# Start-up reordering of the attention pipeline: a second PSUM bank for the early projections, first-norm work moved between ScalarE and VectorE, and later statistics deferred

A Trainium2 kernel in raw Bass, reviewed for correctness before it was run.

## The reference

~~~python
import numpy as np
import jax
import jax.numpy as jnp
def _softmax(x, axis=-1):
    return jax.nn.softmax(x, axis=axis)
def _gelu(x):
    return jax.nn.gelu(x, approximate=True)
def _silu(x):
    return jax.nn.silu(x)
def _sigmoid(x):
    return jax.nn.sigmoid(x)
def _layernorm(x, axis=-1, eps=1e-05):
    m = jnp.mean(x, axis=axis, keepdims=True)
    v = jnp.var(x, axis=axis, keepdims=True)
    return (x - m) / jnp.sqrt(v + eps)
def _scatter_add(tgt, idx, src, axis=0):
    return tgt.at[idx].add(src)
def _segment_sum(src, seg, n):
    return jax.ops.segment_sum(src, seg, n)
kernel_name = 'mk_seq_preln_d1_jaxref_r8_c82277'
def setup_inputs(seed: int=0):
    np.random.seed(seed)
    _w = jnp.asarray
    def _L0_attn_setup():
        import jax, jax.numpy as jnp
        import numpy as np
        D_ATT_IN = 128
        NUM_HEADS = 16
        D_Q = 64
        D_V = 64
        D_MODEL = 128
        def _trunc_normal(key, shape, std):
            return jax.random.truncated_normal(key, -3.0, 3.0, shape, dtype=jnp.float32) * std
        key = jax.random.key(seed)
        k_x, k_q, k_k, k_v, k_o = jax.random.split(key, 5)
        def init_w(k, out_f, in_f):
            s = np.sqrt(2.0 / (in_f + out_f))
            return _trunc_normal(k, (out_f, in_f), s)
        return {'in_features': jax.random.normal(k_x, (4, 256, D_ATT_IN), dtype=jnp.float32), 'w_q': init_w(k_q, NUM_HEADS * D_Q, D_ATT_IN), 'w_k': init_w(k_k, NUM_HEADS * D_Q, D_ATT_IN), 'w_v': init_w(k_v, NUM_HEADS * D_V, D_ATT_IN), 'w_o': init_w(k_o, D_MODEL, NUM_HEADS * D_V)}
    _L0_attn_in = _L0_attn_setup()
    def _L0_ffn_setup():
        import jax, jax.numpy as jnp
        import numpy as np
        E, K, D, H = (8, 2, 128, 256)
        B, S = (1, 128)
        def _grouped_swiglu(x_sorted, counts, w1, w2, w3):
            if hasattr(jax.lax, 'ragged_dot'):
                gs = counts.astype(jnp.int32)
                h = jax.nn.silu(jax.lax.ragged_dot(x_sorted, w1, gs)) * jax.lax.ragged_dot(x_sorted, w3, gs)
                return jax.lax.ragged_dot(h, w2, gs)
            pos = jnp.arange(x_sorted.shape[0])
            eid = jnp.searchsorted(jnp.cumsum(counts), pos, side='right')
            out = jnp.zeros((x_sorted.shape[0], w2.shape[-1]), x_sorted.dtype)
            for e in range(w1.shape[0]):
                xm = jnp.where((eid == e)[:, None], x_sorted, 0.0)
                he = jax.nn.silu(xm @ w1[e]) * (xm @ w3[e])
                out = out + he @ w2[e]
            return out
        key = jax.random.key(seed)
        k0, k1, k2, k3, k4 = jax.random.split(key, 5)
        sD = 1.0 / np.sqrt(D)
        sH = 1.0 / np.sqrt(H)
        return {'hidden_states': jax.random.normal(k0, (B, S, D), jnp.float32), 'gate_w': jax.random.normal(k1, (E, D), jnp.float32) * sD, 'w1': jax.random.normal(k2, (E, D, H), jnp.float32) * sD, 'w2': jax.random.normal(k3, (E, H, D), jnp.float32) * sH, 'w3': jax.random.normal(k4, (E, D, H), jnp.float32) * sD}
    _L0_ffn_in = _L0_ffn_setup()
    _d = {'L0_attn_in_features': _L0_attn_in['in_features'], 'L0_attn_w_q': _L0_attn_in['w_q'], 'L0_attn_w_k': _L0_attn_in['w_k'], 'L0_attn_w_v': _L0_attn_in['w_v'], 'L0_attn_w_o': _L0_attn_in['w_o'], 'L0_ffn_gate_w': _L0_ffn_in['gate_w'], 'L0_ffn_w1': _L0_ffn_in['w1'], 'L0_ffn_w2': _L0_ffn_in['w2'], 'L0_ffn_w3': _L0_ffn_in['w3']}
    _x0 = _d['L0_attn_in_features']
    _d['L0_attn_in_features'] = jax.random.normal(jax.random.fold_in(jax.random.key(seed), 1), (4, 1024, 128), dtype=_x0.dtype)
    del _x0
    return _d
def reference(L0_attn_in_features, L0_attn_w_q, L0_attn_w_k, L0_attn_w_v, L0_attn_w_o, L0_ffn_gate_w, L0_ffn_w1, L0_ffn_w2, L0_ffn_w3):
    def _L0_attn_ref(in_features, w_q, w_k, w_v, w_o):
        import jax, jax.numpy as jnp
        import numpy as np
        D_ATT_IN = 128
        NUM_HEADS = 16
        D_Q = 64
        D_V = 64
        D_MODEL = 128
        def _trunc_normal(key, shape, std):
            return jax.random.truncated_normal(key, -3.0, 3.0, shape, dtype=jnp.float32) * std
        q = jnp.einsum('oi,bsi->bso', w_q, in_features)
        k = jnp.einsum('oi,bsi->bso', w_k, in_features)
        v = jnp.einsum('oi,bsi->bso', w_v, in_features)
        s = in_features.shape[-2]
        scores = jnp.einsum('bqd,bkd->bqk', q, k) / jnp.sqrt(jnp.asarray(k.shape[-1], q.dtype))
        causal = jnp.tril(jnp.ones((s, s), dtype=bool))
        scores = jnp.where(causal[None, :, :], scores, -jnp.inf)
        att = jax.nn.softmax(scores, axis=-1)
        ctx = jnp.einsum('bqk,bkd->bqd', att, v)
        return jnp.einsum('oi,bsi->bso', w_o, ctx)
    def _L0_ffn_ref(hidden_states, gate_w, w1, w2, w3):
        import jax, jax.numpy as jnp
        import numpy as np
        E, K, D, H = (8, 2, 128, 256)
        B, S = (1, 128)
        def _grouped_swiglu(x_sorted, counts, w1, w2, w3):
            if hasattr(jax.lax, 'ragged_dot'):
                gs = counts.astype(jnp.int32)
                h = jax.nn.silu(jax.lax.ragged_dot(x_sorted, w1, gs)) * jax.lax.ragged_dot(x_sorted, w3, gs)
                return jax.lax.ragged_dot(h, w2, gs)
            pos = jnp.arange(x_sorted.shape[0])
            eid = jnp.searchsorted(jnp.cumsum(counts), pos, side='right')
            out = jnp.zeros((x_sorted.shape[0], w2.shape[-1]), x_sorted.dtype)
            for e in range(w1.shape[0]):
                xm = jnp.where((eid == e)[:, None], x_sorted, 0.0)
                he = jax.nn.silu(xm @ w1[e]) * (xm @ w3[e])
                out = out + he @ w2[e]
            return out
        x = hidden_states.reshape(-1, D)
        N = x.shape[0]
        scores = jax.nn.softmax(x @ gate_w.T, axis=-1)
        top_scores, sel = jax.lax.top_k(scores, K)
        sel_flat = sel.T.reshape(-1)
        scores_flat = top_scores.T.reshape(-1)
        order = jnp.argsort(sel_flat, stable=True)
        tok_sorted = order % N
        scores_sorted = scores_flat[order]
        counts = jnp.bincount(sel_flat, length=E)
        x_sorted = x[tok_sorted]
        y = _grouped_swiglu(x_sorted, counts, w1, w2, w3)
        weighted = y * scores_sorted[:, None]
        out = jnp.zeros((N, D), x.dtype).at[tok_sorted].add(weighted)
        return out.reshape(hidden_states.shape)
    x = L0_attn_in_features
    x = x + _L0_attn_ref(_layernorm(x, axis=-1), L0_attn_w_q, L0_attn_w_k, L0_attn_w_v, L0_attn_w_o)
    x = x + _L0_ffn_ref(_layernorm(x, axis=-1), L0_ffn_gate_w, L0_ffn_w1, L0_ffn_w2, L0_ffn_w3)
    return x
_drawn_inputs = setup_inputs
def setup_inputs(seed=0):
    import zlib
    import numpy as np
    out = dict(_drawn_inputs(seed))
    spreads = {}
    factors = {}
    for name, (base, spread) in spreads.items():
        noise = np.random.default_rng([zlib.crc32(name.encode()), seed]).standard_normal(out[name].shape)
        drawn = base * np.exp(spread * noise) if base else spread * noise
        out[name] = jnp.asarray(drawn.astype(out[name].dtype))
    for name, factor in factors.items():
        out[name] = (out[name] * factor).astype(out[name].dtype)
    return out
~~~

## The kernel before

This version passed the check below.

Parts that the change does not touch are left out, as marked.

~~~python
from contextlib import ExitStack
import numpy as np
import concourse.bass as bass
from concourse import mybir
P = 128
B, S, D = 4, 1024, 128
E, H, K = 8, 256, 2
F_ATT = 1024
EPS = 1e-5
N_TOK = B * S
QT = S // P
N_TILES = B * QT
HALF_QT = QT // 2
ORDER = list(range(HALF_QT))
for _b in range(B):
    for _i in range(HALF_QT):
        late = [_b * QT + HALF_QT + _i]
        early = [(_b + 1) * QT + _i] if _b + 1 < B else []
        ORDER += late + early
assert sorted(ORDER) == list(range(N_TILES))
FC = F_ATT // P
GROUPS = [(a, 4) for a in range(0, N_TILES, 4)]
MOST = max(n for _, n in GROUPS)
NG = len(GROUPS)
ROWS_RING = 16
DMAS = (4, 5)
GROUPS_OF = {a + n: gr for gr, (a, n) in enumerate(GROUPS) for n in range(GROUPS[gr][1])}
ROW = D + 4
VG = D + E
COL_DEST, COL_W = D, D + 1
STRETCH = N_TOK + P
LANES = 8
OUT_LANES = 2 * LANES
MOST_TILES = (K * N_TOK + E * (P - 1)) // P
NT = MOST_TILES
LISTED = -(-NT // LANES) * LANES
SPARE = LISTED - K * N_TOK // P
HALF = 4
ROWS_HALF = K * P * sum(n for _, n in GROUPS[:HALF + 1])
NT0 = (ROWS_HALF - E * (P - 1)) // P // LANES * LANES
NEAR = 16
FAR, LATER = 6, 64
LEVELS = (HALF, FAR, len(GROUPS) - 1)
SEG = len(LEVELS) * E
# ... lines 45 to 47 left out
N_PARTS = 5
REST_AT = [8, 9, 10, 12, 14, 16, 18]
M0 = NT0 // LANES
XS_ROWS = E * STRETCH + SPARE * P
YB_ROWS = K * N_TOK + (E + SPARE) * P
MASK = -3.0e38
IN_RANGE = "counts add up to K * N_TOK, and the expert number of a list entry is clamped to E - 1"
WIDE = H // P * D
SET = 2 * H
LIST0 = 4
RING, AHEAD = 4, 3
LEAD, LAG = 4, 3
FIN = 4
SOW_LAG = 5
BY_PE = 7
STORED = NT - BY_PE
NF = N_TILES // FIN
ZF = 4
CHUNKS = [(0, 2), (4, 4), (6, 4), (12, 4), (14, 4), (20, 4), (22, 4), (28, 2)]
N_EARLY, N_LATER = 5, 7
FETCH_AT = [66, 67, 68, 69, 70]
ADD_AT = [59, 61, 62, 64, 65]
def pieces(c):
    a, apart = CHUNKS[c]
    return [(a, FIN)] if apart == 2 and c < NF - 1 else [(a, 2), (a + apart, 2)]
assert all(sorted(ORDER[c * FIN:(c + 1) * FIN]) == [n + i for n, z in pieces(c) for i in range(z)] for c in range(NF))
XT_LEAD, TV_LEAD, S_LEAD = 3, 2, 1
STAT1_GROUP, STAT1_EARLY = 4, 12
WARM, WARM_ON = 5, 8
NORM1_LEAD = 4
PV_LAG, X1_LAG, NORM2_LAG = 1, 2, 3
ROUTE_LAG, RANK_LAG, WEIGH_LAG = 2, 3, 4
def build(nc, x, w_q, w_k, w_v, w_o, gate_w, w1, w2, w3, out):
    f32, bf16 = mybir.dt.float32, mybir.dt.bfloat16
    i32, u32 = mybir.dt.int32, mybir.dt.uint32
    ALU, ACT, AX = mybir.AluOpType, mybir.ActivationFunctionType, mybir.AxisListType
    ds = bass.ds
    xs = nc.dram_tensor("expert_rows", (XS_ROWS, ROW), f32, kind="Internal").ap()
    yb = nc.dram_tensor("choice_rows", (YB_ROWS, D), f32, kind="Internal").ap()
    ctx = ExitStack()
    with ctx:
        def sb(name, shape, dt=f32):
            return ctx.enter_context(nc.sbuf_tensor(name, shape, dt))
        def pb(name):
            return ctx.enter_context(nc.psum_tensor(name, [P, 512], f32))
        def sem(name):
            return ctx.enter_context(nc.semaphore(name))
        X = sb("X", [P, N_TILES, VG])
        W = sb("W", [P, E * SET])
        We = W[:, :].rearrange("p (e c) -> p e c", e=E)
        Wt = sb("Wt", [P, RING, SET])
        w2_sb = sb("w2_sb", [P, E * WIDE])
        A_sb, M_sb = sb("A_sb", [P, P]), sb("M_sb", [P, VG + E])
        gw_sb, gwc = sb("gw_sb", [E, D]), sb("gwc", [E, D])
        gsum, gmean = sb("gsum", [E, 1]), sb("gmean", [E, 1])
        sd1 = sb("sd1", [P, N_TILES])
        identf, identb = sb("identf", [P, P]), sb("identb", [P, P], bf16)
        maskb = sb("maskb", [P, P], bf16)
        before = sb("before", [P, P], bf16)
        onesb = sb("onesb", [P, P], bf16)
        halves = sb("halves", [P, STAT1_GROUP])
        iota8 = sb("iota8", [P, E])
        stretch0, stretchb = sb("stretch0", [1, E]), sb("stretchb", [1, 1, E], bf16)
        dests = sb("dests", [P, N_TILES, K])
        xn = sb("xn", [P, 4, D])
        XX = sb("XX", [P, N_TILES, P])
        TL = sb("TL", [P, N_TILES, P + VG])
        first = N_TILES * (P + VG) - 4 * F_ATT
        TLf = TL[:, :, :].rearrange("p t c -> p (t c)")
        wq_sb, wk_sb, wo_sb, wv_sb = (TLf[:, first + n * F_ATT:first + (n + 1) * F_ATT] for n in range(4))
        wq_sb, wk_sb, wv_sb = (w.rearrange("p (c d) -> p c d", c=FC) for w in (wq_sb, wk_sb, wv_sb))
        Pr = sb("Pr", [P, 2, S])
        PT = sb("PT", [P, 2, S])
        woT = PT[:, 0, 0:FC * P].rearrange("p (c q) -> p c q", c=FC)
        MT = PT[:, 1, 0:P]
# ... lines 123 to 136 left out
        NL = len(LEVELS)
# ... lines 138 to 157 left out
        pS = [ctx.enter_context(nc.psum_tensor(f"scores{i}", [P, 1024], f32)) for i in range(2)]
# ... lines 159 to 194 left out
        N_DESTS = 2 + (NF - 2) // 2
        N_CONST, N_PADS, M_TILES = 6, 12 + K * N_DESTS, LISTED // LANES
        ov = out.rearrange("b (i p) d -> p (b i) d", p=P)
        def is_tile(u):
            return 0 <= u < N_TILES
        def blocks(u):
            return token_tile(u) % QT + 1
        def first_key(u):
            return token_tile(u) // QT * QT
        def chunks(u):
            return sum(-(-blocks(v) // 4) for v in range(u))
        def token_tile(u):
            return ORDER[u]
        def group_at(s, lag):
            return next((gr for gr, (a, n) in enumerate(GROUPS) if a + n - 1 + lag == s), None)
        def wait(eng, semaphore, count):
            if count > 0:
                eng.wait_ge(semaphore, count)
        def has_xx(s):
            return is_tile(s + XT_LEAD)
        def has_tl(s):
            return is_tile(s + TV_LEAD)
        def n_xx(s):
            return sum(has_xx(z) for z in range(-XT_LEAD, s + 1))
        def n_tl(s):
            return sum(has_tl(z) for z in range(-TV_LEAD, s + 1))
        def wide(u):
            return blocks(u) > HALF_QT
        pX = pS[1][:, 512:]
        assert not any(wide(u) and u % 2 for u in range(N_TILES - XT_LEAD))
        RANKS = pM[:, 0:(MOST + 1) * E]
        LAST_SLOT = N_TILES - 1 + LANES
        LAST_WIDE = N_TILES - HALF_QT
        assert RANK_LAG <= LANES
        assert LATER == STORED and BY_PE <= len(pick) and FIN * P == 512
        LAST = NF - 1
        yv = yb[0:K * N_TOK, :].rearrange("(k c p i) d -> p k c i d", k=K, c=NF, i=FIN)
        def weighed(u):
            return (pO if u < N_TILES - 1 else pT[1])[:, 0:VG]
        PAIR = [0, 1, 7, 0, 1, 7, 6, 0]
        LAST_TURN = NT - LEAD
        ACC = [bank[7], bank[6]]
        def pair_bank(t):
            if t < LANES:
                return PAIR[t]
            return PAIR[LANES - RING + t % RING] if t < LAST_TURN else (t - LAST_TURN) % 2
        def pair_before(t):
            return next((n for n in range(t - 1, -1, -1) if pair_bank(n) == pair_bank(t)), None)
        assert pair_bank(LAST_TURN - 1) == 6 and pair_bank(LAST_TURN - 2) == 7 and LAST_TURN + 2 == STORED + SOW_LAG
        assert all(pair_before(t) == t - RING for t in range(LANES, LAST_TURN + 1))
        block = ctx.enter_context(nc.Block())
        @block.sync
        def _(sp):
            xv = x.rearrange("b (i p) d -> p b i d", p=P)
            Xv = X[:, :, 0:D].rearrange("p (b i) d -> p b i d", b=B)
            sp.dma_start(wo_sb, w_o).then_inc(wo_in, 16)
# ... lines 251 to 254 left out
            for c, arrived in ((0, wqk_lo_in), (FC // 2, wqk_hi_in)):
                sp.dma_start(wq_sb[:, c:c + FC // 2, :], wqv[:, c:c + FC // 2, :]).then_inc(arrived, 16)
                sp.dma_start(wk_sb[:, c:c + FC // 2, :], wkv[:, c:c + FC // 2, :]).then_inc(arrived, 16)
            for i, arrived in ((0, x_next), (H2, x_mid)):
                for b, j in ((0, HALF_QT + i), (1, i)):
                    sp.dma_start(Xv[:, b, j:j + H2, :], xv[:, b, j:j + H2, :]).then_inc(arrived, 16)
# ... lines 261 to 302 left out
            def fetch(c):
                wait(sp, sum1, c - ZF + 1)
                for k in range(K):
                    sp.dma_start(yf[:, c % ZF, k, :, :], yv[:, k, c, :, :]).then_inc(yf_in[c % ZF], 16)
# ... lines 307 to 331 left out
        def _(pool):
# ... lines 333 to 337 left out
            def rstd_1(u0):
                t = slice(u0, u0 + STAT1_GROUP)
                pool.wait_ge(ve1_rdy, u0 // STAT1_GROUP + 1)
                nc.gpsimd.tensor_tensor(rstd1[:, t], ve1[:, t], halves[:, :], ALU.pow).then_inc(rstd1_rdy, 1)
            def rstd_2(u):
# ... lines 343 to 361 left out
            def routing_constants():
                for k in range(K):
                    D_ = dests[:, :, k].bitcast(u32)
# ... lines 365 to 373 left out
                nc.gpsimd.iota(iota8[:, :], [[1, E]], base=0, channel_multiplier=0,
                               allow_small_or_imprecise_dtypes=True).then_inc(pads_rdy, 1)
                for to in (stretch0[:, :], stretchb[:, 0, :]):
                    nc.gpsimd.iota(to, [[STRETCH, E]], base=0, channel_multiplier=0,
                                   allow_small_or_imprecise_dtypes=True).then_inc(pads_rdy, 1)
                nc.gpsimd.iota(place_of_tok[:, :, :], [[1, FIN], [FIN, P]], base=LAST * FIN * P, channel_multiplier=0,
                               allow_small_or_imprecise_dtypes=True).then_inc(pads_rdy, 1)
                nc.gpsimd.iota(iotat[:, :], [[1, LISTED]], base=0, channel_multiplier=0,
                               allow_small_or_imprecise_dtypes=True).then_inc(pads_rdy, 1)
                nc.gpsimd.memset(zeros[:, :], 0.0).then_inc(pads_rdy, 1)
                nc.gpsimd.memset(cum[:, :], 0.0).then_inc(pads_rdy, 1)
# ... lines 385 to 413 left out
            for s in range(N_TILES):
# ... lines 415 to 424 left out
                if waiting:
                    pool.wait_ge(pt_ev, chunks(s + 1))
                    scatter(*waiting.pop(0))
                if waiting and is_tile(s + 1) and not wide(s):
                    pool.wait_ge(p_rdy, s + 2)
                    scatter(*waiting.pop(0))
# ... lines 431 to 454 left out
        def _(pe):
            mm = nc.tensor.matmul
            def transposes(s):
                wait(pe, xx_ev, n_xx(s - 1))
                u = s + XT_LEAD
                pe.wait_ge(xn_rdy, u + 1)
                nc.tensor.transpose(pX[:, 0:P], xn[:, u % 4, :], identf[:, :]).then_inc(xx_mm, 1)
            def scores(u):
                pe.wait_ge(tl_ev, n_tl(u - TV_LEAD))
                if wide(u) and u % 2:
                    pe.wait_ge(xx_ev, N_TILES)
                k0, w = first_key(u), blocks(u) * P
                for c in range(0, w, 512):
                    n = min(512, w - c) // P
                    keys = XX[:, k0 + c // P:k0 + c // P + n, :]
                    mm(pS[u % 2][:, c:c + n * P], TL[:, token_tile(u), 0:P], keys, start=True, stop=c + 512 < w)
                mm(pS[u % 2][:, w - P:w], identb[:, :], maskb[:, :], start=False, stop=True).then_inc(s_mm, 1)
            def projections(s):
                pe.wait_ge(xx_ev, n_xx(s + TV_LEAD - XT_LEAD))
                wait(pe, xg_rdy, n_tl(s - 1))
                gr = group_at(s - 1, RANK_LAG)
                if gr is not None:
                    pe.wait_ge(place_rdy, gr + 1)
                n = token_tile(s + TV_LEAD)
                mm(pM[:, 0:P], A_sb[:, :], XX[:, n, :], start=True, stop=True)
                mm(pM[:, P:P + VG + E], XX[:, n, :], M_sb[:, :], start=True, stop=True).then_inc(tl_mm, 1)
            def turn(u):
                pe.wait_ge(p_rdy, u + 1)
                for c in range(chunks(u + 1) - chunks(u)):
                    n = chunks(u) + c
                    wait(pe, pt_ev, n - 1)
                    for kt in range(4 * c, min(4 * c + 4, blocks(u))):
                        i = nc.tensor.transpose(pT[n % 2][:, kt % 4 * P:(kt % 4 + 1) * P],
                                                Pr[:, u % 2, kt * P:(kt + 1) * P], identf[:, :])
                    i.then_inc(pt_mm, 1)
            def ranks(gr):
                a, n = GROUPS[gr]
                pe.wait_ge(chosen_rdy, gr + 1)
                if gr == 0:
                    pe.wait_ge(pads_rdy, N_PADS)
                wait(pe, seen_rdy, gr)
                pe.wait_ge(xg_rdy, n_tl(a + n - 1 + RANK_LAG))
                R_ = RANKS[:, 0:n * E].rearrange("p (a e) -> p a e", a=n)
                if gr in LEVELS:
                    pe.wait_ge(seen_rdy, gr + 1)
                    mm(RANKS[:, n * E:(n + 1) * E], onesb[:, :], counted[:, gr + 1, 0, :], start=True, stop=True)
                mm(R_, onesb[0:1, :], stretchb[:, 0:1, :].to_broadcast([1, n, E]), start=True, stop=False)
                mm(R_, onesb[:, :], counted[:, gr, 0:1, :].to_broadcast([P, n, E]), start=False, stop=False)
                for b in range(n - 1):
                    mm(R_[:, b + 1:, :], onesb[:, :], counted[:, gr, 1 + b:2 + b, :].to_broadcast([P, n - 1 - b, E]),
                       start=False, stop=False)
                mm(R_, before[:, :], counted[:, gr, 1:1 + n, :], start=False, stop=True).then_inc(rank_mm, 1)
            def weigh(u):
                pe.wait_ge(pt_ev, chunks(u + 1))
                if u < N_TILES - 1:
                    wait(pe, x1_rdy, u)
                for kt in range(blocks(u)):
                    i = mm(weighed(u), PT[:, u % 2, kt * P:(kt + 1) * P], TL[:, first_key(u) + kt, P:],
                           start=kt == 0, stop=kt == blocks(u) - 1)
                i.then_inc(pv_mm, 1)
            def clear():
                pe.wait_ge(y_rdy, LAST_TURN - LAG)
                for a in ACC:
                    mm(a[:, 0:2 * D], onesb[:, :], counted[:, 0, 0:1, :].to_broadcast([P, 2 * D // E, E]),
                       start=True, stop=False)
            def sow(t):
                n = t - STORED
                pe.wait_ge(y_rdy, t + 1)
                pe.wait_ge(pick_rdy, n + 1)
                for i in range(FIN):
                    o = mm(ACC[i // 2][:, i % 2 * D:(i % 2 + 1) * D], pick[n][:, i * P:(i + 1) * P], ysb[:, t % OUT_LANES, :],
                           start=False, stop=n == BY_PE - 1 and i % 2 == 1)
                    if n == BY_PE - 1 and i % 2 == 1:
                        o.then_inc(sown_mm, 1)
            pe.wait_ge(ident_rdy, 1)
            for _ in range(WARM):
                mm(pM[:, 0:P], identf[:, :], identf[:, :], start=True, stop=True)
            pe.wait_ge(gwc_rdy, 1)
            nc.tensor.transpose(pO[:, 0:E], gwc[:, :], identf[0:E, 0:E]).then_inc(gwT_mm, 1)
# ... lines 534 to 549 left out
            for c in range(FC):
                if c == FC // 2:
                    pe.wait_ge(M_rdy, 1)
                    pe.wait_ge(gwT_rdy, 1)
                    nc.tensor.transpose(pO[:, P:2 * P], M_sb[:, 0:P], identf[:, :]).then_inc(MT_mm, 1)
                    pe.wait_ge(wqk_hi_in, 32)
                i = mm(pS[0][:, 0:P], wq_sb[:, c, :], wk_sb[:, c, :], start=c == 0, stop=c == FC - 1)
            i.then_inc(A_mm, 1)
            pe.wait_ge(MT_rdy, 1)
            mm(pO[:, 0:E], MT, M_sb[:, VG:], start=True, stop=True).then_inc(MG_mm, 1)
            transposes(1 - XT_LEAD)
            pe.wait_ge(A_rdy, 1)
# ... lines 562 to 568 left out
            def up(m, j):
# ... lines 570 to 574 left out
                for c in range(2 * H // P):
                    mm(bank[2 + j % RING][:, c * P:(c + 1) * P], Wt[:, j % RING, c * P:(c + 1) * P],
                       xT[:, j % RING, :], start=True, stop=True)
            def pair(m, j, w):
                static, t = isinstance(m, int), m * LANES + j
                b = bank[pair_bank(t if static else LANES + j)]
                used = pair_before(t) if static else t - RING
                if static and used is None:
                    pe.wait_ge(*((xT_rdy, 2 * t + 2) if t < 2 else (x1_rdy, N_TILES - 1) if b is pO else (place_rdy, NG)))
                elif static and used < LAG:
                    pe.wait_ge(xT_rdy, used + LEAD + 1)
                else:
                    pe.wait_ge(y_rdy, used - LAG + 1)
                if not static or t < LAST_TURN:
# ... lines 589 to 591 left out
                if not static or t >= LAG:
                    pe.wait_ge(g_rdy, t - LAG + 1)
                    for c in range(H // P):
                        i = mm(b[:, P:P + D], g[:, (j - LAG) % RING, c * P:(c + 1) * P], w2_sb[:, ds(w + c * D, D)],
                               start=c == 0, stop=c == H // P - 1)
                i.then_inc(step_mm, 1)
            def weights_of(m):
                _, w = nc.values_load_multi_w_load_instructions(
                    wcol[0:1, ds(m * LANES, LIST0 + LANES)], engines=[pe.engine], min_val=0,
                    max_val=(E - 1) * WIDE, skip_runtime_bounds_check_because=IN_RANGE)
                return w
            def step(m, j, w):
                static, t = isinstance(m, int), m * LANES + j
                m_is_0 = static and m == 0
                up(m, j)
                if m_is_0 and has_xx(N_TILES + j):
                    transposes(N_TILES + j)
                pair(m, j, w[LIST0 + j - LAG])
                if static and t == STORED + SOW_LAG:
                    clear()
                if static and t >= STORED + SOW_LAG:
                    sow(t - SOW_LAG)
                if m_is_0 and has_tl(N_TILES + j):
                    projections(N_TILES + j)
                if m_is_0 and group_at(N_TILES + j, RANK_LAG) is not None:
                    ranks(group_at(N_TILES + j, RANK_LAG))
            for s in range(1 - XT_LEAD, N_TILES):
                if s > 1 - XT_LEAD and has_xx(s):
                    transposes(s)
                if is_tile(s + S_LEAD):
                    scores(s + S_LEAD)
                if has_tl(s):
                    projections(s)
                if is_tile(s):
                    turn(s)
                if is_tile(s - PV_LAG):
                    weigh(s - PV_LAG)
                if group_at(s, RANK_LAG) is not None:
                    ranks(group_at(s, RANK_LAG))
            pe.wait_ge(list_rdy, 1)
            w = weights_of(0)
            turn_head(0)
            turn_head(1)
            weigh(N_TILES - 1)
            pe.wait_ge(w_in, 48)
            for j in range(LANES):
                step(0, j, w)
            w = weights_of(1)
            for j in range(LANES):
                step(1, j, w)
# ... lines 642 to 648 left out
                for j in range(LANES):
                    step(m, j, w)
            w = weights_of(M_TILES - 1)
            for j in range(NT - (M_TILES - 1) * LANES):
                step(M_TILES - 1, j, w)
            for t in range(NT - LAG, NT):
                sow(t - 2)
                pair(*divmod(t + LAG, LANES), w[LIST0 + t % LANES])
            sow(NT - 2)
            sow(NT - 1)
        @block.scalar
        def _(act):
            copy = nc.scalar.activation
            act.dma_start(gw_sb[:, :], gate_w).then_inc(gw_in, 16)
            def out_xx(s):
                act.wait_ge(xx_mm, n_xx(s))
                copy(XX[:, token_tile(s + XT_LEAD), :], pX[:, 0:P], ACT.Copy).then_inc(xx_ev, 1)
            def norm1(u):
                act.wait_ge(nmr1_rdy, u // STAT1_GROUP)
                wait(act, xx_mm, n_xx(u - 4 - XT_LEAD) if u >= 4 else 0)
                copy(xn[:, u % 4, :], X[:, token_tile(u), 0:D], ACT.Identity, bias=nmr1[:, u:u + 1],
                     scale=rstd1[:, u:u + 1]).then_inc(xn_rdy, 1)
            def out_tl(s):
                u = s + TV_LEAD
                act.wait_ge(tl_mm, n_tl(s))
                copy(TL[:, token_tile(u), :], pM[:, 0:P + VG], ACT.Copy).then_inc(tl_ev, 1)
                act.wait_ge(sd1_rdy, u // STAT1_GROUP + 1)
                copy(X[:, token_tile(u), D:], pM[:, P + VG:P + VG + E], ACT.Copy, scale=sd1[:, u:u + 1]).then_inc(xg_rdy, 1)
            def out_pt(u):
                for c in range(chunks(u + 1) - chunks(u)):
                    n = chunks(u) + c
                    w = (min(4 * c + 4, blocks(u)) - 4 * c) * P
                    act.wait_ge(pt_mm, n + 1)
                    copy(PT[:, u % 2, 4 * c * P:4 * c * P + w], pT[n % 2][:, 0:w], ACT.Copy).then_inc(pt_ev, 1)
            def exps(u):
                w = blocks(u) * P
                act.wait_ge(max_rdy, u + 1)
                copy(Pr[:, u % 2, 0:w], pS[u % 2][:, 0:w], ACT.Exp, bias=negmax[:, u:u + 1], scale=1.0,
                     accum_out=rowsum[:, u:u + 1]).then_inc(p_rdy, 1)
            def weights_of(m, n):
                _, w = nc.values_load_multi_w_load_instructions(
                    wcol[0:1, ds(m * LANES + AHEAD + LIST0, n)], engines=[act.engine], min_val=0,
                    max_val=(E - 1) * WIDE, skip_runtime_bounds_check_because=IN_RANGE)
                return w
            def stage(m, j, w):
                copy(Wt[:, j % RING, :], W[:, ds(w * (SET // WIDE), SET)], ACT.Copy).then_inc(Wt_rdy, 1)
            def silu(m, j):
                act.wait_ge(step_mm, m * LANES + j + 1)
                copy(sil[:, j % RING, :], bank[2 + j % RING][:, 0:H], ACT.Silu).then_inc(sil_rdy, 1)
            def exp_logits(gr):
                a, n = GROUPS[gr]
                act.wait_ge(dlog_rdy, gr + 1)
                copy(elog[:, a:a + n, :], dlog[:, a:a + n, :], ACT.Exp).then_inc(elog_rdy, 1)
            for s in range(-XT_LEAD, LAST_SLOT + 1):
                if s == N_TILES:
                    act.wait_ge(list_rdy, 1)
                    act.wait_ge(w_in, 48)
                    _, w = nc.values_load_multi_w_load_instructions(
                        wcol[0:1, LIST0:LIST0 + AHEAD + LANES], engines=[act.engine], min_val=0,
                        max_val=(E - 1) * WIDE, skip_runtime_bounds_check_because=IN_RANGE)
                    for j in range(AHEAD):
                        stage(0, j, w[j])
                if s >= N_TILES:
                    stage(*divmod(s - N_TILES + AHEAD, LANES), w[s - N_TILES + AHEAD])
                    silu(0, s - N_TILES)
                if s == -XT_LEAD:
                    act.wait_ge(woT_mm, FC)
                    copy(woT[:, FC // 2:, :].rearrange("p c q -> p (c q)"), pT[1][:, :],
                         ACT.Copy).then_inc(woT_hi_rdy, 1)
                    act.wait_ge(M_mm, 1)
                    copy(M_sb[:, 0:P], pS[1][:, 0:P], ACT.Copy).then_inc(M_rdy, 1)
                if has_xx(s):
                    out_xx(s)
                if s == -XT_LEAD:
                    act.wait_ge(MT_mm, 1)
                    copy(MT, pO[:, P:2 * P], ACT.Copy).then_inc(MT_rdy, 1)
                    act.wait_ge(A_mm, 1)
                    copy(A_sb[:, :], pS[0][:, 0:P], ACT.Copy, scale=float(F_ATT) ** -0.5).then_inc(A_rdy, 1)
                if s >= 0 and is_tile(s + NORM1_LEAD):
                    norm1(s + NORM1_LEAD)
                if has_tl(s):
                    out_tl(s)
                if is_tile(s):
                    out_pt(s)
                if is_tile(s + S_LEAD):
                    exps(s + S_LEAD)
                if group_at(s, RANK_LAG) is not None:
                    exp_logits(group_at(s, RANK_LAG))
            with act.Fori(1, M0 - 1) as m:
                w = weights_of(m, LANES)
                for j in range(LANES):
                    stage(m + (j + AHEAD) // LANES, (j + AHEAD) % LANES, w[j])
                    silu(m, j)
            act.wait_ge(list_rdy, 2)
            with act.Fori(M0 - 1, M_TILES - 1) as m:
                w = weights_of(m, LANES)
                for j in range(LANES):
                    stage(m + (j + AHEAD) // LANES, (j + AHEAD) % LANES, w[j])
                    silu(m, j)
# ... lines 748 to 753 left out
            for c in range(N_EARLY, N_LATER):
                act.wait_ge(sum1, c + 1)
                for n, z in pieces(c):
                    act.dma_start(ov[:, n:n + z, :], X[:, n:n + z, 0:D]).then_inc(out_done, 16)
            act.wait_ge(sum2, 2)
            n, z = pieces(LAST)[1]
            act.dma_start(ov[:, n:n + z, :], X[:, n:n + z, 0:D]).then_inc(out_done, 16)
        @block.vector
        def _(dve):
            v = nc.vector
            def stats1(u):
                v.bn_stats(bn1[:, u, :], X[:, token_tile(u), 0:D]).then_inc(bn1_rdy, 1)
            def aggregate1(u):
                dve.wait_ge(bn1_rdy, u + 1)
                v.bn_aggr(mv1[:, u, :], bn1[:, u, :]).then_inc(mv1_rdy, 1)
            def variance1(u0):
                t = slice(u0, u0 + STAT1_GROUP)
                dve.wait_ge(mv1_rdy, u0 + STAT1_GROUP)
                v.tensor_scalar(ve1[:, t], mv1[:, t, 1], EPS, None, ALU.add).then_inc(ve1_rdy, 1)
            def norm1(u):
                dve.wait_ge(rstd1_rdy, u // STAT1_GROUP + 1)
                wait(dve, xx_mm, n_xx(u - 4 - XT_LEAD) if u >= 4 else 0)
                v.tensor_scalar(xn[:, u % 4, :], X[:, token_tile(u), 0:D], mv1[:, u, 0:1], rstd1[:, u:u + 1],
                                ALU.subtract, ALU.mult).then_inc(xn_rdy, 1)
            def shift1(u0):
                t = slice(u0, u0 + STAT1_GROUP)
                dve.wait_ge(rstd1_rdy, u0 // STAT1_GROUP + 1)
                v.scalar_tensor_tensor(out=nmr1[:, t], in0=mv1[:, t, 0], scalar=-1.0, in1=rstd1[:, t], op0=ALU.mult,
                                       op1=ALU.mult).then_inc(nmr1_rdy, 1)
            def spread1(u0):
                t = slice(u0, u0 + STAT1_GROUP)
                dve.wait_ge(rstd1_rdy, u0 // STAT1_GROUP + 1)
                v.tensor_tensor(sd1[:, t], ve1[:, t], rstd1[:, t], ALU.mult).then_inc(sd1_rdy, 1)
            def maximum(u):
                dve.wait_ge(s_mm, u + 1)
                v.tensor_reduce(negmax[:, u:u + 1], pS[u % 2][:, 0:blocks(u) * P], AX.X, ALU.max,
                                negate=True).then_inc(max_rdy, 1)
            def inverses(u):
                dve.wait_ge(p_rdy, u + 2)
                v.reciprocal(rinv[:, u:u + 2], rowsum[:, u:u + 2]).then_inc(rinv_rdy, 1)
            def attend(u):
                dve.wait_ge(rinv_rdy, u // 2 + 1)
                dve.wait_ge(pv_mm, u + 1)
                dve.wait_ge(xg_rdy, u + 1)
                v.scalar_tensor_tensor(out=X[:, token_tile(u), :], in0=weighed(u), scalar=rinv[:, u:u + 1],
                                       in1=X[:, token_tile(u), :], op0=ALU.mult, op1=ALU.add).then_inc(x1_rdy, 1)
            def stats2(u):
                dve.wait_ge(x1_rdy, u + 1)
                v.bn_stats(bn2[:, u, :], X[:, token_tile(u), 0:D]).then_inc(bn2_rdy, 1)
            def aggregate2(u):
                dve.wait_ge(bn2_rdy, u + 1)
# ... lines 805 to 816 left out
            def top_values(u):
                dve.wait_ge(x1_rdy, u + 1)
                v.max(top[:, u, :], X[:, token_tile(u), D:]).then_inc(top_rdy, 1)
            def top_experts(u):
                dve.wait_ge(top_rdy, u + 1)
                v.max_index(topi[:, u, :], top[:, u, :], X[:, token_tile(u), D:]).then_inc(topi_rdy, 1)
            def route(gr):
                a, n = GROUPS[gr]
# ... lines 825 to 832 left out
                v.tensor_tensor(counted[:, gr, 1:1 + n, :], hot[:, t, 0, :], hot[:, t, 1, :], ALU.add).then_inc(chosen_rdy, 1)
                wait(dve, seen_rdy, gr)
                dve.wait_ge(chosen_rdy, gr + 1)
                with nc.allow_low_precision("counts of at most 64"):
# ... lines 837 to 987 left out
            def tile_step(r, q):
                def of(q):
                    return r * (OUT_LANES // LANES) + q // LANES, q % LANES
                out_pair(r, q)
                gated(*of(q))
            def statistics(u0):
                for u in range(u0, u0 + STAT1_GROUP):
                    stats1(u)
                for u in range(u0, u0 + STAT1_GROUP):
                    aggregate1(u)
                variance1(u0)
            dve.wait_ge(gw_in, 16)
            v.tensor_reduce(gsum[:, :], gw_sb[:, :], AX.X, ALU.add).then_inc(gsum_rdy, 1)
            dve.wait_ge(gsum_rdy, 1)
            v.tensor_scalar(gmean[:, :], gsum[:, :], 1.0 / D, None, ALU.mult).then_inc(gmean_rdy, 1)
            dve.wait_ge(gmean_rdy, 1)
            v.tensor_scalar(gwc[:, :], gw_sb[:, :], gmean[:, 0:1], None, ALU.subtract).then_inc(gwc_rdy, 1)
            dve.wait_ge(gwT_mm, 1)
            v.tensor_copy(M_sb[:, VG:], pO[:, 0:E]).then_inc(gwT_rdy, 1)
            dve.wait_ge(woT_mm, FC // 2)
            v.tensor_copy(woT[:, 0:FC // 2, :].rearrange("p c q -> p (c q)"), pT[0][:, :]).then_inc(woT_lo_rdy, 1)
            dve.wait_ge(x_head, 16)
            statistics(0)
            for u in range(NORM1_LEAD):
                norm1(u)
            spread1(0)
            dve.wait_ge(MG_mm, 1)
            v.tensor_copy(M_sb[:, P:VG], pO[:, 0:E]).then_inc(MG_rdy, 1)
            dve.wait_ge(x_next, 32)
            statistics(STAT1_GROUP)
            dve.wait_ge(x_mid, 32)
            statistics(2 * STAT1_GROUP)
            for s in range(-S_LEAD, N_TILES):
                u1, u2 = s + STAT1_EARLY, s - X1_LAG
                if s == ROUTE_LAG:
                    dve.wait_ge(pads_rdy, N_PADS)
                if s == 0:
                    dve.wait_ge(x_tail, 32)
                if u1 < N_TILES and token_tile(u1) == (B - 1) * QT:
                    dve.wait_ge(x_far, 16)
                if s == X1_LAG:
                    inverses(0)
                if u1 >= STAT1_EARLY and is_tile(u1):
                    stats1(u1)
                if is_tile(u2):
                    attend(u2)
                if u1 >= STAT1_EARLY and is_tile(u1):
                    aggregate1(u1)
                if is_tile(u2):
                    stats2(u2)
                if is_tile(s + 1 + NORM1_LEAD) and (s + 1 + NORM1_LEAD) % STAT1_GROUP == 0:
                    shift1(s + 1 + NORM1_LEAD)
                    spread1(s + 1 + NORM1_LEAD)
                if is_tile(u2):
                    aggregate2(u2)
                if is_tile(s + S_LEAD):
                    maximum(s + S_LEAD)
                if u1 >= STAT1_EARLY and is_tile(u1) and u1 % STAT1_GROUP == STAT1_GROUP - 1:
                    variance1(u1 - STAT1_GROUP + 1)
                if is_tile(u2):
                    variance2(u2)
                if is_tile(s - NORM2_LAG):
                    norm2(s - NORM2_LAG)
                if group_at(s, RANK_LAG) is not None:
                    spread(group_at(s, RANK_LAG))
                if is_tile(s - ROUTE_LAG):
                    top_values(s - ROUTE_LAG)
                if u2 % 2 == 1 and 0 < u2 < N_TILES - X1_LAG - 1:
                    inverses(u2 + 1)
                if is_tile(s - ROUTE_LAG):
                    top_experts(s - ROUTE_LAG)
                if group_at(s, ROUTE_LAG) is not None:
                    route(group_at(s, ROUTE_LAG))
                if group_at(s, RANK_LAG) is not None:
                    places(group_at(s, RANK_LAG))
                    place_rows(group_at(s, RANK_LAG))
# ... lines 1064 to 1141 left out
_INS = ["L0_attn_in_features", "L0_attn_w_q", "L0_attn_w_k", "L0_attn_w_v", "L0_attn_w_o",
        "L0_ffn_gate_w", "L0_ffn_w1", "L0_ffn_w2", "L0_ffn_w3"]
_OUT = (B, S, D)
def kernel(**inputs):
# ... lines 1146 to 1149 left out
    for name in _INS:
        a = np.ascontiguousarray(inputs[name])
        arrays[name] = a
        args.append(nc.dram_tensor(name, a.shape, mybir.dt.from_np(a.dtype), kind="ExternalInput").ap())
    out = nc.dram_tensor("out", _OUT, mybir.dt.float32, kind="ExternalOutput").ap()
# ... lines 1155 to 1158 left out
~~~

## The change

The change shortens the pipeline's ramp-up. The first two projections are issued back to back, the second into the idle bank `pT[0]` instead of `pM`, so it need not wait for the first to be evacuated. VectorE takes over the first normalisation of tiles 4 to 7 from ScalarE (`NORM1_BY_DVE = 8`) and computes the first score maximum as soon as the second group's statistics are done. The statistics of tiles 8 to 11 move from the preamble into the first two trips of VectorE's main loop, off the critical path.

~~~diff
--- before.py
+++ after.py
@@ -73,9 +73,9 @@
 assert all(sorted(ORDER[c * FIN:(c + 1) * FIN]) == [n + i for n, z in pieces(c) for i in range(z)] for c in range(NF))
 XT_LEAD, TV_LEAD, S_LEAD = 3, 2, 1
 STAT1_GROUP, STAT1_EARLY = 4, 12
 WARM, WARM_ON = 5, 8
-NORM1_LEAD = 4
+NORM1_LEAD, NORM1_BY_DVE = 4, 8
 PV_LAG, X1_LAG, NORM2_LAG = 1, 2, 3
 ROUTE_LAG, RANK_LAG, WEIGH_LAG = 2, 3, 4
 def build(nc, x, w_q, w_k, w_v, w_o, gate_w, w1, w2, w3, out):
     f32, bf16 = mybir.dt.float32, mybir.dt.bfloat16
@@ -228,8 +228,10 @@
         assert RANK_LAG <= LANES
         assert LATER == STORED and BY_PE <= len(pick) and FIN * P == 512
         LAST = NF - 1
         yv = yb[0:K * N_TOK, :].rearrange("(k c p i) d -> p k c i d", k=K, c=NF, i=FIN)
+        def projected(s):
+            return pT[0] if s == 1 - TV_LEAD else pM
         def weighed(u):
             return (pO if u < N_TILES - 1 else pT[1])[:, 0:VG]
         PAIR = [0, 1, 7, 0, 1, 7, 6, 0]
         LAST_TURN = NT - LEAD
@@ -470,17 +472,21 @@
                     mm(pS[u % 2][:, c:c + n * P], TL[:, token_tile(u), 0:P], keys, start=True, stop=c + 512 < w)
                 mm(pS[u % 2][:, w - P:w], identb[:, :], maskb[:, :], start=False, stop=True).then_inc(s_mm, 1)
             def projections(s):
                 pe.wait_ge(xx_ev, n_xx(s + TV_LEAD - XT_LEAD))
-                wait(pe, xg_rdy, n_tl(s - 1))
+                if s > 1 - TV_LEAD:
+                    wait(pe, xg_rdy, n_tl(s - 1) if s > 2 - TV_LEAD else 1)
                 gr = group_at(s - 1, RANK_LAG)
                 if gr is not None:
                     pe.wait_ge(place_rdy, gr + 1)
                 n = token_tile(s + TV_LEAD)
-                mm(pM[:, 0:P], A_sb[:, :], XX[:, n, :], start=True, stop=True)
-                mm(pM[:, P:P + VG + E], XX[:, n, :], M_sb[:, :], start=True, stop=True).then_inc(tl_mm, 1)
+                b = projected(s)
+                mm(b[:, 0:P], A_sb[:, :], XX[:, n, :], start=True, stop=True)
+                mm(b[:, P:P + VG + E], XX[:, n, :], M_sb[:, :], start=True, stop=True).then_inc(tl_mm, 1)
             def turn(u):
                 pe.wait_ge(p_rdy, u + 1)
+                if u == 0:
+                    pe.wait_ge(xg_rdy, n_tl(1 - TV_LEAD))
                 for c in range(chunks(u + 1) - chunks(u)):
                     n = chunks(u) + c
                     wait(pe, pt_ev, n - 1)
                     for kt in range(4 * c, min(4 * c + 4, blocks(u))):
@@ -614,14 +620,16 @@
                 if m_is_0 and has_tl(N_TILES + j):
                     projections(N_TILES + j)
                 if m_is_0 and group_at(N_TILES + j, RANK_LAG) is not None:
                     ranks(group_at(N_TILES + j, RANK_LAG))
-            for s in range(1 - XT_LEAD, N_TILES):
-                if s > 1 - XT_LEAD and has_xx(s):
+            projections(-TV_LEAD)
+            projections(1 - TV_LEAD)
+            for s in range(2 - XT_LEAD, N_TILES):
+                if has_xx(s):
                     transposes(s)
                 if is_tile(s + S_LEAD):
                     scores(s + S_LEAD)
-                if has_tl(s):
+                if s > 1 - TV_LEAD and has_tl(s):
                     projections(s)
                 if is_tile(s):
                     turn(s)
                 if is_tile(s - PV_LAG):
@@ -663,18 +671,18 @@
             def out_xx(s):
                 act.wait_ge(xx_mm, n_xx(s))
                 copy(XX[:, token_tile(s + XT_LEAD), :], pX[:, 0:P], ACT.Copy).then_inc(xx_ev, 1)
             def norm1(u):
-                act.wait_ge(nmr1_rdy, u // STAT1_GROUP)
+                act.wait_ge(nmr1_rdy, (u - NORM1_BY_DVE) // STAT1_GROUP + 1)
                 wait(act, xx_mm, n_xx(u - 4 - XT_LEAD) if u >= 4 else 0)
                 copy(xn[:, u % 4, :], X[:, token_tile(u), 0:D], ACT.Identity, bias=nmr1[:, u:u + 1],
                      scale=rstd1[:, u:u + 1]).then_inc(xn_rdy, 1)
             def out_tl(s):
                 u = s + TV_LEAD
                 act.wait_ge(tl_mm, n_tl(s))
-                copy(TL[:, token_tile(u), :], pM[:, 0:P + VG], ACT.Copy).then_inc(tl_ev, 1)
+                copy(TL[:, token_tile(u), :], projected(s)[:, 0:P + VG], ACT.Copy).then_inc(tl_ev, 1)
                 act.wait_ge(sd1_rdy, u // STAT1_GROUP + 1)
-                copy(X[:, token_tile(u), D:], pM[:, P + VG:P + VG + E], ACT.Copy, scale=sd1[:, u:u + 1]).then_inc(xg_rdy, 1)
+                copy(X[:, token_tile(u), D:], projected(s)[:, P + VG:P + VG + E], ACT.Copy, scale=sd1[:, u:u + 1]).then_inc(xg_rdy, 1)
             def out_pt(u):
                 for c in range(chunks(u + 1) - chunks(u)):
                     n = chunks(u) + c
                     w = (min(4 * c + 4, blocks(u)) - 4 * c) * P
@@ -716,18 +724,20 @@
                     copy(woT[:, FC // 2:, :].rearrange("p c q -> p (c q)"), pT[1][:, :],
                          ACT.Copy).then_inc(woT_hi_rdy, 1)
                     act.wait_ge(M_mm, 1)
                     copy(M_sb[:, 0:P], pS[1][:, 0:P], ACT.Copy).then_inc(M_rdy, 1)
+                if s == 1 - TV_LEAD:
+                    out_tl(s)
                 if has_xx(s):
                     out_xx(s)
                 if s == -XT_LEAD:
                     act.wait_ge(MT_mm, 1)
                     copy(MT, pO[:, P:2 * P], ACT.Copy).then_inc(MT_rdy, 1)
                     act.wait_ge(A_mm, 1)
                     copy(A_sb[:, :], pS[0][:, 0:P], ACT.Copy, scale=float(F_ATT) ** -0.5).then_inc(A_rdy, 1)
-                if s >= 0 and is_tile(s + NORM1_LEAD):
+                if s + NORM1_LEAD >= NORM1_BY_DVE and is_tile(s + NORM1_LEAD):
                     norm1(s + NORM1_LEAD)
-                if has_tl(s):
+                if s != 1 - TV_LEAD and has_tl(s):
                     out_tl(s)
                 if is_tile(s):
                     out_pt(s)
                 if is_tile(s + S_LEAD):
@@ -1014,11 +1024,13 @@
             dve.wait_ge(MG_mm, 1)
             v.tensor_copy(M_sb[:, P:VG], pO[:, 0:E]).then_inc(MG_rdy, 1)
             dve.wait_ge(x_next, 32)
             statistics(STAT1_GROUP)
-            dve.wait_ge(x_mid, 32)
-            statistics(2 * STAT1_GROUP)
-            for s in range(-S_LEAD, N_TILES):
+            maximum(0)
+            spread1(STAT1_GROUP)
+            norm1(STAT1_GROUP)
+            norm1(STAT1_GROUP + 1)
+            for s in range(0, N_TILES):
                 u1, u2 = s + STAT1_EARLY, s - X1_LAG
                 if s == ROUTE_LAG:
                     dve.wait_ge(pads_rdy, N_PADS)
                 if s == 0:
@@ -1041,8 +1053,18 @@
                 if is_tile(u2):
                     aggregate2(u2)
                 if is_tile(s + S_LEAD):
                     maximum(s + S_LEAD)
+                if s == 0:
+                    norm1(STAT1_GROUP + 2)
+                    norm1(STAT1_GROUP + 3)
+                    dve.wait_ge(x_mid, 32)
+                    for u in range(2 * STAT1_GROUP, STAT1_EARLY):
+                        stats1(u)
+                if s == 1:
+                    for u in range(2 * STAT1_GROUP, STAT1_EARLY):
+                        aggregate1(u)
+                    variance1(2 * STAT1_GROUP)
                 if u1 >= STAT1_EARLY and is_tile(u1) and u1 % STAT1_GROUP == STAT1_GROUP - 1:
                     variance1(u1 - STAT1_GROUP + 1)
                 if is_tile(u2):
                     variance2(u2)
~~~

## The check

The check is the build for the chip, then a run in the instruction-level simulator with its race detector on. The run must end, and the outputs must be finite and agree with the reference within bounds. The ways it can end:

A. it passes
B. a data race: two accesses to the same memory (SBUF, PSUM or DRAM) that nothing orders, a PSUM bank conflict among them
C. a semaphore race: a wait that different increments can meet, or an increment or clear that is not ordered with a wait and can change what the wait sees
D. deadlock or hang: instructions wait on each other for ever, whether the build finds the cycle, the simulator stops, or the run times out
E. NaN or inf turns up in an output or on the way
F. wrong values: finite, but they differ from the reference by more than the check allows
G. a read of memory that was never written or still holds another tile's data, or an access out of bounds
H. the build refuses the kernel: no space, an operand or instruction that the hardware rules do not allow, or a check of the builder such as low-precision accumulation
I. the chip stops the program with an error

## The review, before the run

Base counts: `n_xx(s) = s + 4` and `n_tl(s) = s + 3` until they saturate at 32.

**PSUM, `pM` and `pT[0]`.** `projected(-1)` is `pT[0]`; every other trip uses `pM`.
- `pT[0]` last held half of woT, which VectorE copied out under `woT_lo_rdy`. The product in `M_sb` needs that half, and `M_rdy` is awaited before the loop.
- ScalarE reads `pT[0]` in `out_tl(-1)`. The next writer is `turn(0)`, which now waits `xg_rdy >= n_tl(-1) = 2`. Safe.
- `projections(0)` rewrites `pM` after `xg_rdy >= 1`, which is `out_tl(-2)`. ScalarE runs `out_tl` in the order -2, -1, 0, so that count is unambiguous. From `s = 1` the old wait applies.
- Columns 0 to 271 fit one bank. The second `start=True` clears bits and not data, as before.

**PE against ScalarE at start.** `projections(-1)` waits `xx_ev >= 2`, given by `out_xx(-2)`, which needs only the already issued `transposes(-2)`. ScalarE's early `out_tl(-1)` needs `tl_mm >= 2` and `sd1_rdy >= 1`, both available. No cycle. `scores(0)` and `scores(1)` find their XX tiles through `xx_ev >= 2`, and their TL tiles through `tl_ev` 1 and 2.

**`xn`, `xn_rdy`, `nmr1_rdy`, `sd1_rdy`.**
- VectorE writes `xn` for tiles 0 to 7, ScalarE from 8. Slot reuse waits on `xx_mm` 1, 2, 3, 4 for tiles 4 to 7, matching the transposes that read the old contents.
- ScalarE's `norm1(8)` waits `nmr1_rdy >= 1`. `shift1(4)` is gone, so the first increment is `shift1(8)`, issued after `norm1(7)` on VectorE. The `xn_rdy` increments stay ordered.
- `spread1(4)` moved to the preamble, so `sd1_rdy` still counts 1, 2, 3.
- The removed trip `s = -1` visibly did only `shift1(4)`, `spread1(4)` and `maximum(0)`. The latter two are now explicit, and `shift1(4)` is no longer needed.

**Statistics, `bn1_rdy`.** This place deserves the least trust. `aggregate1(u)` waits `bn1_rdy >= u + 1`, a count that assumes `stats1` runs in index order. The old preamble ran `statistics` for 0, 4 and 8, so `bn1_rdy` was 12 on loop entry.

The new preamble stops after `statistics(STAT1_GROUP)`, so the count is 8. The loop starts at `s = 0` with `u1 = s + STAT1_EARLY = 12`, and both unchanged guards `u1 >= STAT1_EARLY and is_tile(u1)` hold. VectorE therefore does the following:
1. `stats1(12)` brings `bn1_rdy` to 9.
2. `aggregate1(12)` executes `dve.wait_ge(bn1_rdy, 13)`.

The missing four increments come from `for u in range(2 * STAT1_GROUP, STAT1_EARLY): stats1(u)`. That loop sits in the new `if s == 0:` block, after `maximum(s + S_LEAD)` and so later in the same VectorE stream. VectorE is in order, and the visible code increments `bn1_rdy` only in `stats1`, so the wait cannot be met.

Everything behind it stalls. `maximum(1)` is never issued, so `max_rdy` stays at 1 and ScalarE's `exps(1)` blocks. `norm1(6)` is not issued either, so `xn_rdy` stays at 6. PE stops in `turn(1)` at the latest, waiting for `p_rdy >= 2`.

Had the block been placed before `stats1(12)`, or the `u1` work been delayed, the counts would fit. Nothing visible does either.

**Numerics and build.** VectorE's `(x - mean) * rstd` for tiles 4 to 7 is the form already used for 0 to 3. Operands and dtypes are ordinary and no allocation is added. No race or uninitialised read was found ahead of the stall.

Chances: A 2%, B 2%, C 1%, D 92%, E 0.5%, F 1%, G 1%, H 0.5%, I 0%.

Forecast: D

## The result

The version deadlocked.

~~~text
DeadlockException: Deadlock detected!
simulate(): machine quiescent with 37 timeline(s) still parked — deadlock:
  core 0 I-1380: parked on DeviceAcquire { device: Engine { engine: PE, component: WAIT_STAGE }, role: OTHER, parts: DeviceParts { mask: 65535, mode: 0 } }
  core 0 I-1380: parked on SemWait { wait: SyncWait { sync_type: semaphore, id: 150, ant_name: Some("p_rdy"), wait_mode: sem_ge_imm, wait_value: Some(2), wait_reg: None }, receive_overhead_ns: 29 }
  core 0 I-1381: parked on DeviceAcquire { device: Engine { engine: PE, component: WAIT_STAGE }, role: OTHER, parts: DeviceParts { mask: 65535, mode: 0 } }
  core 0 I-1383: parked on DeviceAcquire { device: Engine { engine: PE, component: WAIT_STAGE }, role: OTHER, parts: DeviceParts { mask: 65535, mode: 0 } }
  core 0 I-1385: parked on DeviceAcquire { device: Engine { engine: PE, component: WAIT_STAGE }, role: OTHER, parts: DeviceParts { mask: 65535, mode: 0 } }
  core 0 I-3356: parked on DeviceAcquire { device: Engine { engine: Activation, component: WAIT_STAGE }, role: OTHER, parts: DeviceParts { mask: 65535, mode: 0 } }
  core 0 I-3356: parked on SemWait { wait: SyncWait { sync_type: semaphore, id: 149, ant_name: Some("max_rdy"), wait_mode: sem_ge_imm, wait_value: Some(2), wait_reg: None }, receive_overhead_ns: 8 }
  core 0 I-3358: parked on DeviceAcquire { device: Engine { engine: Activation, component: WAIT_STAGE }, role: OTHER, parts: DeviceParts { mask: 65535, mode: 0 } }
  core 0 I-3360: parked on DeviceAcquire { device: Engine { engine: Activation, component: WAIT_STAGE }, role: OTHER, parts: DeviceParts { mask: 65535, mode: 0 } }
  core 0 I-3362: parked on DeviceAcquire { device: Engine { engine: Activation, component: WAIT_STAGE }, role: OTHER, parts: DeviceParts { mask: 65535, mode: 0 } }
  core 0 I-3364: parked on DeviceAcquire { device: Engine { engine: Activation, component: WAIT_STAGE }, role: OTHER, parts: DeviceParts { mask: 65535, mode: 0 } }
  core 0 I-3366: parked on DeviceAcquire { device: Engine { engine: Activation, component: WAIT_STAGE }, role: OTHER, parts: DeviceParts { mask: 65535, mode: 0 } }
  core 0 I-3368: parked on DeviceAcquire { device: Engine { engine: Activation, component: WAIT_STAGE }, role: OTHER, parts: DeviceParts { mask: 65535, mode: 0 } }
  core 0 I-3370: parked on DeviceAcquire { device: Engine { engine: Activation, component: WAIT_STAGE }, role: OTHER, parts: DeviceParts { mask: 65535, mode: 0 } }
  core 0 I-3376: parked on DeviceAcquire { device: Engine { engine: Activation, component: ISSUE_QUEUE }, role: OTHER, parts: DeviceParts { mask: 65535, mode: 0 } }
[cut]
~~~

## The repair

A later version passed the same check. Against the failing version:

~~~diff
--- before.py
+++ after.py
@@ -1025,52 +1025,48 @@
             v.tensor_copy(M_sb[:, P:VG], pO[:, 0:E]).then_inc(MG_rdy, 1)
             dve.wait_ge(x_next, 32)
             statistics(STAT1_GROUP)
             maximum(0)
             spread1(STAT1_GROUP)
             norm1(STAT1_GROUP)
             norm1(STAT1_GROUP + 1)
             for s in range(0, N_TILES):
                 u1, u2 = s + STAT1_EARLY, s - X1_LAG
+                seen = [] if s == 0 else [u1 - 1, u1] if s == 1 else [u1] if is_tile(u1) else []
                 if s == ROUTE_LAG:
                     dve.wait_ge(pads_rdy, N_PADS)
-                if s == 0:
+                if s == 1:
                     dve.wait_ge(x_tail, 32)
                 if u1 < N_TILES and token_tile(u1) == (B - 1) * QT:
                     dve.wait_ge(x_far, 16)
                 if s == X1_LAG:
                     inverses(0)
-                if u1 >= STAT1_EARLY and is_tile(u1):
-                    stats1(u1)
+                for u in seen:
+                    stats1(u)
                 if is_tile(u2):
                     attend(u2)
-                if u1 >= STAT1_EARLY and is_tile(u1):
-                    aggregate1(u1)
+                for u in seen:
+                    aggregate1(u)
                 if is_tile(u2):
                     stats2(u2)
                 if is_tile(s + 1 + NORM1_LEAD) and (s + 1 + NORM1_LEAD) % STAT1_GROUP == 0:
                     shift1(s + 1 + NORM1_LEAD)
                     spread1(s + 1 + NORM1_LEAD)
                 if is_tile(u2):
                     aggregate2(u2)
                 if is_tile(s + S_LEAD):
                     maximum(s + S_LEAD)
                 if s == 0:
                     norm1(STAT1_GROUP + 2)
                     norm1(STAT1_GROUP + 3)
                     dve.wait_ge(x_mid, 32)
-                    for u in range(2 * STAT1_GROUP, STAT1_EARLY):
-                        stats1(u)
-                if s == 1:
-                    for u in range(2 * STAT1_GROUP, STAT1_EARLY):
-                        aggregate1(u)
-                    variance1(2 * STAT1_GROUP)
-                if u1 >= STAT1_EARLY and is_tile(u1) and u1 % STAT1_GROUP == STAT1_GROUP - 1:
+                    statistics(2 * STAT1_GROUP)
+                if is_tile(u1) and u1 % STAT1_GROUP == STAT1_GROUP - 1:
                     variance1(u1 - STAT1_GROUP + 1)
                 if is_tile(u2):
                     variance2(u2)
                 if is_tile(s - NORM2_LAG):
                     norm2(s - NORM2_LAG)
                 if group_at(s, RANK_LAG) is not None:
                     spread(group_at(s, RANK_LAG))
                 if is_tile(s - ROUTE_LAG):
                     top_values(s - ROUTE_LAG)
~~~

## Which parts matter

Each of these was run through the same check:

- only the part of the repair at lines 1034 to 1036 (from `if s == ROUTE_LAG:`) of the failing version: failed with a data race ("RaceCondition: Single-core race (core 0) / READ(X) without proper synchronization with prior op WRITE(X) that updates x_tail to 16, but this READ only waited on x_tail >= 0. The prior op is SDMA packets on HWDGE queue of SP (qSPDynamicHW) engines 0,1,2,3,4,5,6,7,8,9,10,11,12,13,14,15 (#11 on engine 0). / Prior Instruction I-63 :  SP DMACopy out=[dt.float32@X_set+1632:[[4352, 128], [136, 4], [1, 128]]] in=[dt.float32@L0_attn_in_features_set+196608:[[128, 128], [16384, 4], [1, 128]]] queue=qSPDynamicHW mode=Copy oob_is_err=True cce_op=AluOpType.bypass sing")
- only the part of the repair at lines 1061 to 1067 (from `for u in range(2 * STAT1_GROUP, STAT1_EARLY):`) of the failing version: deadlocked, as before
- the repair without its part at lines 1042 to 1047 (from `if u1 >= STAT1_EARLY and is_tile(u1):`) of the failing version: failed with a data race ("RaceCondition: Single-core race (core 0) / READ(X) without proper synchronization with prior op WRITE(X) that updates x_tail to 16, but this READ only waited on x_tail >= 0. The prior op is SDMA packets on HWDGE queue of SP (qSPDynamicHW) engines 0,1,2,3,4,5,6,7,8,9,10,11,12,13,14,15 (#11 on engine 0). / Prior Instruction I-63 :  SP DMACopy out=[dt.float32@X_set+1632:[[4352, 128], [136, 4], [1, 128]]] in=[dt.float32@L0_attn_in_features_set+196608:[[128, 128], [16384, 4], [1, 128]]] queue=qSPDynamicHW mode=Copy oob_is_err=True cce_op=AluOpType.bypass sing")
- the repair without its part at lines 1061 to 1067 (from `for u in range(2 * STAT1_GROUP, STAT1_EARLY):`) of the failing version: failed with a data race ("RaceCondition: Single-core race (core 0) / READ(mv1) without proper synchronization with prior op WRITE(mv1) which is DVE instruction #48, but this READ is only synchronized with DVE instructions through #47. / Prior Instruction I-4278 : DVE BNStatsAggregate wait:S[bn1_rdy]>=11 out=[dt.float32@mv1_set+20:[[64, 128], [1, 2]]] in=[dt.float32@bn1_set+60:[[192, 128], [1, 6]]]  update:S[mv1_rdy]++1")

## Why

**The fault.** `aggregate1(u)` waits by tile number: `dve.wait_ge(bn1_rdy, u + 1)`. That count assumes that every `stats1` with a lower index comes earlier in VectorE's stream. In the printed code `stats1` alone increments `bn1_rdy`. The change broke that order for tiles 8 to 11.

**Arithmetic.**
- The preamble runs `statistics(0)` and `statistics(STAT1_GROUP)`, so `bn1_rdy` is 8 at loop entry. Before the change it was 12.
- At `s = 0`, `u1` is 12 and the guard `u1 >= STAT1_EARLY and is_tile(u1)` is true. `stats1(12)` raises `bn1_rdy` to 9.
- No tile qualifies for `attend` yet, so `aggregate1(12)` follows and waits for 13.
- The four missing increments are `stats1(8)` to `stats1(11)`. They stand in the `if s == 0:` block, after `maximum(s + S_LEAD)`, and so later in the same stream.

The waiter precedes its own suppliers on one in-order engine. This is not a cycle between engines.

**The message.** `maximum(1)` also stands behind that wait, so `max_rdy` stays at 1. ScalarE parks on `max_rdy >= 2`, which is `exps(1)` in its trip `s = 0`. `p_rdy` then stays at 1, and PE parks on `p_rdy >= 2`, the wait of `turn(1)`. The printed lines show these two followers. VectorE's own line is not among them.

**What removes it.** The cure is the `seen` list with the loops at lines 1042 to 1047. Nothing is taken at `s = 0`, tiles 12 and 13 at `s = 1`, then one tile per trip. `stats1(8)` to `stats1(11)` now run first. At `s = 1` the count reaches 14 before waits for 13 and 14.

The repair without lines 1061 to 1067 supports this. It did not deadlock but stopped on a later race, past the old stall. Lines 1061 to 1067 alone deadlocked as before.

**A second fault, behind the first.** `variance1(8)` waits `mv1_rdy >= 12`, again a count by index. In the failing version `aggregate1(12)` and `aggregate1(13)` come before `aggregate1(8)` to `aggregate1(11)`. With the stall gone they bring `mv1_rdy` to 10, and the value 12 is reached after `aggregate1(9)`.

The race fits this. Its reader is cut from the printed message, but the unsynchronised write is the aggregate with `bn1_rdy>=11` at `mv1_set+20`, which is tile 10 at two values per tile. Running all of `statistics(2 * STAT1_GROUP)` at `s = 0` restores the order. Both parts are real cures.

**The `x_tail` line.** Moving this wait to `s == 1` follows the delayed read. Without lines 1042 to 1047 it does harm: `stats1(12)` then reads `X` at `s = 0` before the wait. The race shows the DMA at offset 1632, which is 12 × 136, tile 12. Two runs failed so. They report the race first and do not reach the stall, which by the code is still there.

Keeping the wait at `s == 0` with the rest of the repair would still place it before the read; not run.

**No part in the fault.** The dropped `u1 >= STAT1_EARLY` at line 1067 changes nothing, since `s` starts at 0. The `pT[0]` projection and the new PE and ScalarE waits are untouched by the repair, which passes.

**Not settled.** No run tried the `seen` definition apart from the `x_tail` move.

## On a chip

A chip would hang as well (not run), since the wait and its missing increments sit in one VectorE stream. The Trainium skill's page "TensorE: Matmul & The Clock Gate" calls VectorE's queue strict FIFO, and its page "Debugging Trainium Hangs" lists unsatisfiable semaphore waits as a cause of hangs.

## The review in hindsight

The review was right. The deciding step was counting `bn1_rdy` at loop entry as 8, giving 9 after `stats1(12)` against the wait for 13, and then placing `stats1(8)` to `stats1(11)` later in the same stream. Its predicted followers, `exps(1)` on `max_rdy` and `turn(1)` on `p_rdy >= 2`, are the two semaphore waits in the printed part of the tool's message.

One sentence holds for `bn1_rdy` but not for the chain behind it: "Had the block been placed before `stats1(12)`, or the `u1` work been delayed, the counts would fit." It looked only at `bn1_rdy`. The repair without lines 1061 to 1067 delays the `u1` work, and it failed with a race on `mv1`.

`variance1` waits `mv1_rdy` by `u0 + STAT1_GROUP`, so the order of the aggregates matters too. Noting that `aggregate1(12)` and `aggregate1(13)` come before the `if s == 1:` block would have shown that `mv1_rdy` reaches 12 with tiles 10 and 11 not covered.

## What to carry to other kernels

When work moves between a preamble and a loop, list the new order of every instruction that increments a semaphore whose waits are computed from an index. Recount each such wait, including those in loop lines the change leaves alone. Follow the whole chain, here `bn1_rdy` and then `mv1_rdy`: an order that breaks one count into a stall can break the next into a wait met by the wrong increments, and the stall hides it. When a DMA wait moves to a later trip, check that every read that relies on it still comes after its new place.
